# A change to a kernel

A Trainium2 kernel in raw Bass. Each change is traced through the code before it is run; then its result is given, and at the end why.

## The inputs

The reference program's inputs, by name, type and shape:

~~~text
x: float32 [6250, 128]
src: int32 [206250]
dst: int32 [206250]
edge_type_9: int32 [206250]
L0_gnn_W_msg: float32 [128, 128]
L0_gnn_b_msg: float32 [128]
L0_gnn_edge_embed: float32 [9, 128]
L0_gnn_W_ih: float32 [384, 128]
L0_gnn_W_hh: float32 [384, 128]
L0_gnn_b_ih: float32 [384]
L0_gnn_b_hh: float32 [384]
L1_gnn_fc_weight: float32 [128, 128]
L1_gnn_attn: float32 [1, 1, 128]
L1_gnn_eps: float32 [1]
~~~

## The kernel

This version passes the check below. Parts that the changes do not touch are left out, as marked.

~~~python
from contextlib import ExitStack, contextmanager
import concourse.bass as bass
from concourse import mybir
F32 = mybir.dt.float32
F16 = mybir.dt.float16
BF16 = mybir.dt.bfloat16
I32 = mybir.dt.int32
ALU = mybir.AluOpType
ACT = mybir.ActivationFunctionType
AX = mybir.AxisListType
RMAX = bass.bass_isa.ReduceOp.max
P = 128
CHUNK = 7
NC = 4
GROUP = CHUNK * NC
STEP = 4
NS = GROUP // STEP
# ... lines 18 to 20 left out
NODES = P
QUAD = 4
W = 6
CG = P // W
ROWS = CG * W
GB = ROWS // CG
BATCH = 7
RING = 2 * BATCH
CB = 3
GATHERED = 22
# ... lines 31 to 33 left out
def graph_layers(nc, x, src, dst, edge_type, W_msg, b_msg, edge_embed, W_ih, W_hh, b_ih, b_hh,
                 fc_weight, attn, eps, out):
    N, D = x.shape
    E = src.shape[0]
    NT = edge_embed.shape[0]
# ... lines 39 to 43 left out
    NTL = NQ * QUAD
    SPANS = -(-N // P)
    NPAD = NTL * NODES
# ... lines 47 to 49 left out
    BESIDE = GATHERED - 1
    CT = GC * GROUP
    CGN = CT // CG
    NBK = -(-CT // ROWS)
    CTX = NBK * P
    LO = P - NT
    HI = -(-N // LO)
    HW = HI * W
    PW = 3 * D + NT
    XROW = PW + 1
    WIDE = max(NPAD, NTL * D, HI * ROWS, 4 * CTX)
    assert CT == CGN * CG and CGN % 2 == 0 and BESIDE + 2 < CGN // 2 and (2 * CG) % RING == 0 and (2 * CG) % CB == 0
    assert N + P <= NPAD + 1 and HW <= 512 and PW <= 512 and NBK <= 16 and 3 * CTX <= NTL * D
    assert N * 2203 < 2 ** 24 and all(n * 2203 >> 18 == n // LO for n in range(N))
    rows = nc.dram_tensor("rows", [NPAD, 2 * D], F32).ap()
    parts = nc.dram_tensor("parts", [NPAD, 3 * D], BF16).ap()
    first_of = nc.dram_tensor("first_of", [1, P * KW], I32).ap()
    column_of = nc.dram_tensor("column_of", [1, P * KW], I32).ap()
    first_row = nc.dram_tensor("first_row", [1, P * KW], F32).ap()
# ... lines 69 to 74 stand in the diff
    with ExitStack() as whole:
        def sb(name, shape, dt, ctx=whole):
            return ctx.enter_context(nc.sbuf_tensor(name, shape, dt))
        def psum(name, shape, dt, ctx):
            return ctx.enter_context(nc.psum_tensor(name, shape, dt))
        def sem(name):
            return whole.enter_context(nc.semaphore(name))
        nodes = sb("nodes", [NODES, NTL, D], F32)
        work = sb("work", [P, WIDE], F32)
        sums = sb("sums", [P, max(NPAD, 4 * CTX)], F32)
        small_rows = sb("small_rows", [P, max(NPAD, HI * D)], F32)
        counts = small_rows[0:NT, :]
# ... lines 87 to 91 left out
        ident = sb("ident", [P, P], F32)
        ident_b = sb("ident_b", [P, P], BF16)
        wT = sb("wT", [P, 8, D], F32)
        table = sb("table", [NT, D], F32)
# ... lines 96 to 99 left out
        c_x = sb("c_x", [NODES, 1], F32)
        ones = sb("ones", [P, 1], F32)
        rdeg = sb("rdeg", [NODES, NTL], F32)
        stats = sb("stats", [NODES, QUAD, 6], F32)
        moments = sb("moments", [NODES, NTL, 2], F32)
        rstd = sb("rstd", [NODES, NTL], F32)
# ... lines 106 to 111 stand in the diff
            with eng.Fori(0, bodies) as k:
                yield k
        def node_of(eng, k):
            return eng.value_load(first_of[:, bass.ds(k, 1)], min_val=0, max_val=N - 1)
        def column(eng, k):
            return eng.value_load(column_of[:, bass.ds(k, 1)], min_val=0, max_val=TILES - GROUP)
# ... lines 118 to 120 left out
        x_parts = sb("x_parts", [P, HI, XROW], BF16, layer0)
        tab = sb("tab", [P, 3, max(NBK * ROWS, CT + CG)], F16, layer0)
        column_no = sb("column_no", [P, NBK, GB], F32, layer0)
        base_i = sb("base_i", [1, NBK, GB], I32, layer0)
        with ExitStack() as ph:
# ... lines 126 to 164 left out
            unit = sb("unit", [P, NG], F32, ph)
# ... lines 166 to 205 left out
            lo_cut = sem("lo_cut")
# ... lines 207 to 218 left out
            xf, xr = N // LO, N % LO
# ... lines 220 to 222 left out
            with nc.Block() as block:
                @block.sync
                def _(sp):
# ... lines 226 to 240 left out
                    if xr:
                        sp.dma_start(stage[0:xr, xf, :], x[xf * LO:N, :]).then_inc(stage_in[1], 16)
                    sp.wait_ge(pads_done, 3)
                    for tab_i, edges in ((dst_i, dst), (src_i, src), (type_i, edge_type)):
# ... lines 245 to 248 left out
                        at = full * P * GROUP
# ... lines 250 to 253 left out
                        if rl:
                            sp.dma_start(tab_i[rp:rp + 1, full * GROUP:full * GROUP + rl],
                                         edges[at + rp * GROUP:E].rearrange("(p j) -> p j", p=1)
# ... lines 257 to 263 left out
                    sp.dma_start(dst_left[CT:TILES, :].rearrange("t e -> (t e)").rearrange("(g p j) -> p g j", p=P,
                                                                                       j=GROUP),
                                 dst_t[:, CT:TILES].rearrange("p (g j) -> p g j", j=GROUP)).then_inc(left_out, 16)
                    sp.dma_start(dst_rows, dst_t[:]).then_inc(dst_out, 16)
# ... lines 268 to 273 stand in the diff
                    sp.wait_ge(left_out, 16 * (2 + (br > 0)))
                    sp.wait_ge(dst_out, 48)
                    sp.wait_ge(tables_out, 48)
                @block.gpsimd
                def _(pool):
# ... lines 279 to 282 left out
                    pool.memset(ident[:], 0.0).then_inc(zeroed, 1)
# ... lines 284 to 288 left out
                    pool.affine_select(out=head_of[:], in_=head_of[:], compare_op=ALU.not_equal, fill=1.0, base=0,
                                       pattern=[[-CG, GB], [0, CG]], channel_multiplier=1).then_inc(heads_done, 1)
# ... lines 291 to 304 left out
                def _(act):
# ... lines 306 to 327 left out
                    def cut_high(i):
                        b0, b1 = half_b[i]
                        act.wait_ge(stage_in[i], 16 * (1 + (i == 1 and xr > 0)))
                        act.copy(x_parts[0:LO, b0:b1, 0:D], stage[0:LO, b0:b1, :]).then_inc(hi_cut, 1)
                    def cut_mid(i):
                        b0, b1 = half_b[i]
                        act.wait_ge(rest_cut, i + 1)
                        act.copy(x_parts[0:LO, b0:b1, D:2 * D], stage[0:LO, b0:b1, :]).then_inc(mid_cut, 1)
                    act.wait_ge(w_turned, 8)
                    act.copy(wT[:, 0:4, :], w_ps[:, 0:4, :]).then_inc(w_copied, 1)
                    act.copy(wT[:, 4:8, :], w_ps[:, 4:8, :]).then_inc(w_copied, 1)
# ... lines 339 to 347 left out
                def _(pe):
# ... lines 349 to 354 left out
                    for i in range(8):
                        pe.transpose(w_ps[:, i, :], raw[:, i, :], ident[:]).then_inc(w_turned, 1)
# ... lines 357 to 366 left out
                    for g in range(GB):
                        mm = pe.matmul(small_ps[0:ROWS, 256 + g * NBK:256 + (g + 1) * NBK],
                                       spread_of[0:ROWS, g, :, :].rearrange("p t d -> p (t d)"),
                                       from_head[0:ROWS, :], start=True, stop=True)
                    mm.then_inc(head_summed, 1)
# ... lines 372 to 378 left out
                def _(dve):
# ... lines 380 to 400 left out
                    dve.scalar_tensor_tensor(out=row_f[:, 1:2], in0=row_i[:, 1:2], scalar=-float(W),
                                             in1=row_f[:, 0:1], op0=ALU.mult, op1=ALU.add).then_inc(coding, 1)
# ... lines 403 to 405 left out
                    dve.tensor_copy(x_parts[:, :, 3 * D:PW],
                                    ident[:, LO:P].unsqueeze(1).to_broadcast([P, HI, NT])).then_inc(parts_set, 1)
# ... lines 408 to 422 left out
                    dve.scalar_tensor_tensor(out=low_f, in0=high_i, scalar=-float(LO), in1=src_w,
                                             op0=ALU.mult, op1=ALU.add).then_inc(low_done, 1)
# ... lines 425 to 434 left out
                    dve.scalar_tensor_tensor(out=code_0, in0=high_i, scalar=float(W), in1=near,
                                             op0=ALU.mult, op1=ALU.add).then_inc(coding, 1)
# ... lines 437 to 460 left out
                    for i, (b0, b1) in enumerate(half_b):
                        dve.wait_ge(hi_cut, i + 1)
                        dve.tensor_tensor(stage[0:LO, b0:b1, :], stage[0:LO, b0:b1, :],
                                          x_parts[0:LO, b0:b1, 0:D], ALU.subtract).then_inc(rest_cut, 1)
# ... lines 465 to 479 left out
                    dve.tensor_tensor(far[:], far[:], dst_t[:, last], ALU.add).then_inc(prep, 1)
# ... lines 481 to 485 left out
                    for i, (b0, b1) in enumerate(half_b):
                        dve.wait_ge(mid_cut, i + 1)
                        dve.tensor_tensor(x_parts[0:LO, b0:b1, 2 * D:3 * D], stage[0:LO, b0:b1, :],
                                          x_parts[0:LO, b0:b1, D:2 * D], ALU.subtract).then_inc(lo_cut, 1)
# ... lines 490 to 495 left out
                    dve.tensor_tensor(span_f[:], ext_all[:, NG:2 * NG], ext_all[:, 0:NG], ALU.add).then_inc(prep, 1)
# ... lines 497 to 501 left out
                    dve.tensor_scalar(nwin[:], win_i[:], 1.0, None, ALU.add).then_inc(prep, 1)
                    dve.wait_ge(prep, 7)
                    dve.tensor_tensor_scan(upto[:], unit[:], nwin[:], 0.0, ALU.mult, ALU.add).then_inc(prep, 1)
# ... lines 505 to 522 left out
                    dve.tensor_reduce(of_k[:, 0, :], past[:], AX.X, ALU.add).then_inc(prep, 1)
# ... lines 524 to 528 left out
                    dve.tensor_reduce(of_k[:, 1, :], prod[:], AX.X, ALU.add).then_inc(prep, 1)
                    dve.wait_ge(prep, 15)
                    dve.tensor_reduce(of_k[:, 2, :], past[:], AX.X, ALU.add).then_inc(prep, 1)
                    dve.wait_ge(prep, 17)
                    dve.tensor_tensor(of_k[:, 2, :], k_f[:], of_k[:, 2, :], ALU.subtract).then_inc(prep, 1)
                    dve.tensor_scalar(of_k[:, 1, :], of_k[:, 1, :], low[:, 0:1], None, ALU.add).then_inc(prep, 1)
                    dve.wait_ge(prep, 19)
                    dve.scalar_tensor_tensor(out=first_k[:], in0=of_k[:, 2, :], scalar=float(P), in1=of_k[:, 1, :],
                                             op0=ALU.mult, op1=ALU.add).then_inc(prep, 1)
# ... lines 538 to 540 left out
                    dve.tensor_scalar(first_k[:], first_k[:], float(N - 1), None, ALU.min).then_inc(tables_done, 1)
# ... lines 542 to 544 left out
                    dve.scalar_tensor_tensor(out=first_k[:], in0=last_past[:], scalar=FAR, in1=first_k[:],
                                             op0=ALU.mult, op1=ALU.add).then_inc(tables_done, 1)
        with layer0 as ph:
            cols_sb = work[:, 0:HI * ROWS].bitcast(BF16).rearrange("p (u h c) -> p u h c", u=2, c=ROWS)
            left = sb("left", [P, RING, P], BF16, ph)
            right = sb("right", [P, RING, HW], BF16, ph)
            now = sb("now", [P, 2, 3, CG], F32, ph)
            turned_s = sb("turned_s", [P, 2, PW], F32, ph)
            place = sb("place", [P, 2, P], F32, ph)
# ... lines 554 to 570 stand in the diff
            now_done = sem("now_done")
            made = sem("made")
            counted = sem("counted")
            c_copied = sem("c_copied")
            applied = sem("applied")
            s_copied = sem("s_copied")
            place_done = sem("place_done")
# ... lines 578 to 583 stand in the diff
            body_taken = sem("body_taken")
            idx_in = [sem(f"idx_in0_{c}") for c in range(NC)]
# ... lines 586 to 601 stand in the diff
                trips = eng.value_load(trips_i[0:1, 0:1], min_val=1, max_val=2 * MAXB)
                with eng.Fori(0, trips) as k:
                    yield k
            @contextmanager
            def every_rest(eng):
                trips = eng.value_load(rest_i[0:1, 0:1], min_val=1, max_val=2 * MAXB)
                with eng.Fori(0, trips) as k:
                    yield k
# ... lines 610 to 621 stand in the diff
                    with every_left(sp) as k:
                        at_body = sp.snap(body, min_val=0, max_val=P * KW - 1)
                        col = column(sp, at_body)
                        sp.wait_ge(body_taken, k + 1)
                        sp.sem_inc(body_begun, 1)
                        sp.dma_start(dst_now[:], dst_left[bass.ds(col, GROUP), :].rearrange("t e -> (t e)")
                                     .rearrange("(p j) -> p j", j=GROUP)).then_inc(body_in, 16)
                        sp.dma_start(type_now[:], type_rows[:, bass.ds(col, GROUP)]).then_inc(body_in, 16)
                        sp.dma_start(first_now[:], first_row[:, bass.ds(at_body, 1)].to_broadcast([P, 1])
                                     ).then_inc(body_in, 16)
                        sp.dma_start(at_now[0:1, 0:1], first_of[:, bass.ds(at_body, 1)]).then_inc(body_in, 16)
                        for c in range(NC):
                            sp.wait_ge(summed, NC * k + c + 1)
                            sp.sem_inc(body_begun, 1)
                            sp.dma_start(idx[:, c, :], src_rows[:, bass.ds(col + c * CHUNK, CHUNK)]
                                         ).then_inc(idx_in[c], 16)
# ... lines 638 to 656 stand in the diff
                def _(dve):
                    def columns_of(g, h):
                        dve.tensor_copy(now[:, h, :, :], tab[:, :, bass.ds(CG * g, CG)]).then_inc(now_done, 1)
                    def add_group(g, at):
                        dve.wait_ge(posted, g + 3)
                        dve.wait_ge(added, 2 * g + 2)
                        dve.tensor_tensor(sums[:, bass.ds(at, P)], sums[:, bass.ds(at, P)], out_ps[:, 0:P], ALU.add
                                          ).then_inc(added, 1)
                        dve.tensor_tensor(counts[:, bass.ds(at, P)], counts[:, bass.ds(at, P)],
                                          out_ps[0:NT, P:2 * P], ALU.add).then_inc(added, 1)
                    def place_of(g, h):
                        dve.tensor_scalar(place[0:ROWS, h, :], iota_f[0:ROWS, :],
                                          column_no[0:ROWS, :, :].rearrange("p b g -> p (b g)")[:, bass.ds(g, 1)],
                                          None, ALU.is_equal).then_inc(place_done, 1)
                    def base_of(g):
                        return dve.value_load(base_i[:].rearrange("o b g -> o (b g)")[:, bass.ds(g, 1)],
                                              min_val=0, max_val=N - 1)
                    def begin_body(j, now_at):
                        dve.wait_ge(body_in, 64 * j + 64)
                        dve.wait_ge(hot_done, NC * j + 1)
                        dve.tensor_scalar(dl[:], dst_now[:], first_now[:], None, ALU.subtract).then_inc(dl_done, 1)
                        dve.sem_inc(body_begun, 1)
                        dve.reg_mov(now_at, dve.value_load(at_now[0:1, 0:1], min_val=0, max_val=N - 1))
                    def make_hot(j, c):
                        if c == 0:
# ... lines 682 to 688 stand in the diff
                            hot[:, c % 2, :, :],
                            iota_f[:].unsqueeze(1).to_broadcast([P, CHUNK, P]),
                            dl[:, c * CHUNK:(c + 1) * CHUNK].unsqueeze(2).to_broadcast([P, CHUNK, P]),
                            ALU.is_equal).then_inc(hot_done, 1)
                        if c == NC - 1:
# ... lines 694 to 706 stand in the diff
                    def make_pair(k, first, beside):
                        for h in range(2):
                            g = 2 * k + h
                            dve.wait_ge(now_done, g + 1)
                            if not (first and h == 0):
                                dve.sem_inc(at_begun, 1)
                            at = None if first else base_of(g - 2)
                            for t in range(CG):
                                n, s = 2 * CG * k + CG * h + t, (CG * h + t) % RING
                                if beside and CG * h + t == 0:
                                    begin_body(k - 1, body_at)
                                if beside and CG * h + t in HOT_AT:
# ... lines 719 to 733 left out
                                if t == 2 * BATCH - 1:
                                    if not (first and h == 0):
                                        dve.wait_ge(made, CG * g)
                                    columns_of(g + 1, 1 - h)
                            if not first:
                                add_group(g - 2, at)
                            if not (first and h == 0):
                                place_of(g - 1, 1 - h)
                    dve.sem_inc(added, 2)
# ... lines 743 to 749 stand in the diff
                    with dve.Fori(1, BESIDE + 1) as k:
                        make_pair(k, False, True)
                    with dve.Fori(BESIDE + 1, PAIRS) as k:
                        make_pair(k, False, False)
# ... lines 754 to 756 left out
                    add_body(BESIDE - 1, dve.snap(last_at, min_val=0, max_val=N - 1), CGN)
                    with every_rest(dve) as k:
                        j = k + BESIDE
                        begin_body(j, body_at)
                        for c in range(NC):
                            make_hot(j, c)
                        add_body(j, dve.snap(body_at, min_val=0, max_val=N - 1), CGN)
                @block.scalar
                def _(act):
                    def copy_sums(g, h):
# ... lines 767 to 787 stand in the diff
                                act.copy(cols_sb[:, h, :, t * W:(t + 1) * W],
                                         c_ps[:, (CG * h + t) % CB, 0:HW].rearrange("p (h d) -> p h d", d=W)
                                         ).then_inc(c_copied, 1)
                                if t == BLOCKS and not first:
# ... lines 792 to 798 stand in the diff
                        drain(k - 1)
                    with act.Fori(BESIDE + 1, PAIRS) as k:
                        copy_pair(k, False, False)
                    copy_sums(CGN - 2, 0)
# ... lines 803 to 810 stand in the diff
                    def apply(g, h, b0, b1):
                        for b in range(b0, b1):
                            mm = pe.matmul(span_ps[0:ROWS, h, 0:PW], cols_sb[:, h, b, :], x_parts[:, b, 0:PW],
                                           start=(b == 0), stop=(b == HI - 1))
                            if b == HI - 1:
                                mm.then_inc(applied, 1)
                    def ready(g):
                        pe.wait_ge(c_copied, CG * g + CG)
                        pe.wait_ge(s_copied, g + 1)
                    def post(g, h):
# ... lines 821 to 825 left out
                                      start=(i == 0), stop=(i == 2))
                        pe.matmul(out_ps[0:NT, P:2 * P], turned_s[0:ROWS, h, 3 * D:PW], place[0:ROWS, h, :],
                                  start=True, stop=True).then_inc(posted, 1)
                    def sum_tile(j, n):
# ... lines 830 to 844 stand in the diff
                            g = 2 * k + h
                            for t in range(CG):
                                n, s = 2 * CG * k + CG * h + t, (CG * h + t) % RING
                                pe.wait_ge(made, n + 1)
                                if not first or CG * h + t >= CB:
                                    pe.wait_ge(c_copied, n - CB + 1)
                                pe.matmul(c_ps[:, (CG * h + t) % CB, 0:HW], left[:, s, :], right[:, s, :],
                                          start=True, stop=True).then_inc(counted, 1)
                                if t >= BLOCKS and not (first and h == 0):
                                    if t == BLOCKS:
                                        ready(g - 1)
# ... lines 856 to 866 stand in the diff
                        count_pair(k, False, False)
                    ready(CGN - 1)
# ... lines 869 to 877 stand in the diff
            z_s = sb("z_s", [P, QN], F32, ph)
            n_s = sb("n_s", [P, QN], F32, ph)
            t_s = sb("t_s", [P, QN], F32, ph)
            d_s = sb("d_s", [P, QN], F32, ph)
            msg_ps = psum("msg_ps", [P, 512], F32, ph)
            r_ps = psum("r_ps", [P, 512], F32, ph)
            z_ps = psum("z_ps", [P, 512], F32, ph)
            i_ps = psum("i_ps", [P, 512], F32, ph)
            h_ps = psum("h_ps", [P, 512], F32, ph)
            xt_ps = psum("xt_ps", [P, 2, 512], F32, ph)
# ... lines 888 to 897 left out
            with nc.Block() as block:
# ... lines 899 to 924 left out
                def _(act):
                    act.sem_inc(xt_copied, 2)
                    for q in range(NQ):
                        act.wait_ge(xt_done, q + 1)
                        act.copy(work[:, q * QN:(q + 1) * QN], xt_ps[:, q % 2, 0:QN]).then_inc(xt_copied, 1)
                    act.sem_inc(msg_copied, 1)
                    act.sem_inc(z_done, 1)
                    with act.Fori(0, NQ) as q:
                        act.wait_ge(msg_done, q + 1)
                        act.wait_ge(gates, 3 * q + 3)
                        act.copy(msg[:], msg_ps[:, 0:QN]).then_inc(msg_copied, 1)
# ... lines 936 to 943 left out
                def _(dve):
                    dve.sem_inc(pre_done, 2)
                    dve.sem_inc(y_done, 4)
                    with dve.Fori(0, NQ) as q:
# ... lines 948 to 950 left out
                        dve.scalar_tensor_tensor(out=t_s[:], in0=h_ps[:, 0:QN], scalar=bhh[:, 2:3], in1=r_s[:],
                                                 op0=ALU.add, op1=ALU.mult).then_inc(pre_done, 1)
                        dve.wait_ge(pre_done, 2 * q + 3)
                        dve.tensor_tensor(t_s[:], t_s[:], i_ps[:, 0:QN], ALU.add).then_inc(pre_done, 1)
# ... lines 955 to 960 left out
                        dve.tensor_tensor(d_s[:], d_s[:], n_s[:], ALU.add).then_inc(y_done, 1)
                        dve.wait_ge(y_done, 4 * q + 7)
                        dve.tensor_tensor(work[:, cols], work[:, cols], d_s[:], ALU.add).then_inc(y_done, 1)
        with ExitStack() as ph:
# ... lines 965 to 971 left out
            with nc.Block() as block:
# ... lines 973 to 983 left out
                def _(act):
                    act.sem_inc(y_copied, 2)
                    for q in range(NQ):
                        act.wait_ge(y_turned, q + 1)
                        act.copy(nodes[:, q * QUAD:(q + 1) * QUAD, :], y_ps[:, q % 2, :, :]).then_inc(y_copied, 1)
# ... lines 989 to 991 left out
                def _(dve):
                    for q in range(NQ):
# ... lines 994 to 996 left out
                        for i in range(QUAD):
                            dve.bn_stats(stats[:, i, :], nodes[:, q * QUAD + i, :]).then_inc(stats_done, 1)
# ... lines 999 to 1002 left out
                    dve.tensor_scalar(rstd[:], moments[:, :, 1], LN_EPS, None, ALU.add).then_inc(spread, 1)
# ... lines 1004 to 1016 left out
        with ExitStack() as ph:
# ... lines 1018 to 1041 left out
            with nc.Block() as block:
# ... lines 1043 to 1067 left out
                def _(pe):
                    pe.sem_inc(p_done, 2)
                    for q in range(NQ):
# ... lines 1071 to 1086 left out
                        for i in range(QUAD):
                            mm = pe.matmul(p_ps[:, b, i, :], f_s[:, b, i * NODES:(i + 1) * NODES], wT[:, 1, :],
                                           start=True, stop=True)
                        mm.then_inc(p_done, 1)
                @block.scalar
                def _(act):
                    act.sem_inc(f_copied, 2)
                    act.sem_inc(p_copied, 2)
                    def copy_quad(h, b):
# ... lines 1096 to 1098 left out
                        act.copy(f_s[:, b, :], f_ps[:, b, 0:QN]).then_inc(f_copied, 1)
# ... lines 1100 to 1102 left out
                        act.copy(split[:, b, :, 0, :], p_ps[:, b, :, :]).then_inc(p_copied, 1)
# ... lines 1104 to 1115 left out
                def _(sp):
# ... lines 1117 to 1119 left out
                    def store_quad(h, b):
# ... lines 1121 to 1123 left out
                        sp.dma_start(rows_q[:, t, D:2 * D], nodes[:, t, :]).then_inc(feat_out, 16)
# ... lines 1125 to 1133 left out
        with ExitStack() as ph:
            got = sb("got1", [P, NS, STEP, 2 * D], F32, ph)
# ... lines 1136 to 1157 left out
            sum_ps = psum("sum_ps1", [P, 512], F32, ph)
# ... lines 1159 to 1166 left out
            hot_done = sem("hot_done1")
# ... lines 1168 to 1183 left out
            with nc.Block() as block:
                @block.sync
                def _(sp):
                    def load_first(k):
                        sp.dma_start(first_t[:], first_row[:, bass.ds(k, 1)].to_broadcast([P, 1])).then_inc(first_in, 16)
# ... lines 1189 to 1192 left out
                    def load_idx(c, col):
                        sp.dma_start(idx1[:, c, :], src_rows[:, bass.ds(col + c * STEP, STEP)]).then_inc(idx_in[c], 16)
# ... lines 1195 to 1205 left out
                    with every_body(sp) as k:
# ... lines 1207 to 1212 left out
                        sp.dma_start(dl_in[:], dst_rows[:, bass.ds(col, GROUP)]).then_inc(body_in, 16)
                        sp.dma_start(first_dl[:], first_row[:, bass.ds(k, 1)].to_broadcast([P, 1])).then_inc(body_in, 16)
                        sp.dma_start(at_now[0:1, 0:1], first_of[:, bass.ds(k, 1)]).then_inc(body_in, 16)
# ... lines 1216 to 1254 left out
                def _(dve):
                    def weigh(c, n):
                        dve.wait_ge(w_done, n + 2)
                        dve.wait_ge(summed, n + 1)
                        for i in range(STEP):
                            at = c * STEP + i
# ... lines 1261 to 1263 left out
                    def add_body(at, k):
                        dve.wait_ge(summed, NS * k + NS)
                        dve.tensor_tensor(sums[:, bass.ds(at, P)], sums[:, bass.ds(at, P)],
                                          sum_ps[:, 0:P], ALU.add).then_inc(added, 1)
                    dve.memset(got[:, NS - LATE:NS, :, D:2 * D], 0.0).then_inc(zeros_set, 1)
                    dve.memset(whot[:, NS - LATE:NS, :, :], 0.0).then_inc(zeros_set, 1)
                    dve.memset(sums[:, 0:NPAD], 0.0).then_inc(zeros_set, 1)
                    dve.memset(w_s[:, NS - 1, :], 0.0).then_inc(zeros_set, 1)
                    dve.memset(one1[:], 1.0).then_inc(zeros_set, 1)
                    dve.tensor_tensor_reduce(pr_s[:, 0, :], ident[:], iota_f[:], -1.0, 0.0,
                                             ALU.mult, ALU.add, pos[:]).then_inc(zeros_set, 1)
# ... lines 1275 to 1283 left out
                    with every_body(dve) as k:
                        for c in range(NS):
# ... lines 1286 to 1290 left out
                            for i in range(STEP):
                                mm = dve.tensor_tensor_reduce(pr_s[:, i, :], el[:, i, :], er[:, i, :], 1.0, 0.0,
                                                              ALU.mult, ALU.add, q_s[:, c, i:i + 1])
                            mm.then_inc(q_done, 1)
                            dve.wait_ge(q_done, n + 1)
                            dve.tensor_tensor(er, el, er, ALU.add).then_inc(s_done, 1)
# ... lines 1297 to 1308 left out
                            for i in range(STEP):
                                mm = dve.tensor_tensor_reduce(l_s[:, i, :], l_s[:, i, :], a_all[:], 1.0, 0.0,
                                                              ALU.mult, ALU.add, e_s[:, c, i:i + 1])
                            mm.then_inc(e_done, 1)
# ... lines 1313 to 1323 left out
                def _(act):
                    def match(c, k):
# ... lines 1326 to 1328 left out
                        act.wait_ge(hot_done, m + 1)
# ... lines 1330 to 1332 left out
                        act.activation(hot_t[:, c, :], apart1[:], ACT.Relu, scale=-1.0, bias=one1[:]
                                       ).then_inc(hot_done, 1)
# ... lines 1335 to 1338 left out
                    act.sem_inc(hot_done, 1)
# ... lines 1340 to 1342 left out
                    for c in range(TURN):
                        act.wait_ge(dst_in[c], 16)
                        act.wait_ge(less_done, 1)
                        act.wait_ge(hot_done, c + 1)
                        act.activation(apart1[:], dst_b[:, c, :], ACT.Abs, bias=less[:]).then_inc(apart_done, 1)
                        act.wait_ge(apart_done, c + 1)
                        act.activation(hot_t[:, c, :], apart1[:], ACT.Relu, scale=-1.0, bias=one1[:]
                                       ).then_inc(hot_done, 1)
# ... lines 1351 to 1364 left out
                def _(pe):
                    def expand(c, k):
# ... lines 1367 to 1369 left out
                        pe.wait_ge(hot_done, m + 2)
                        for i in range(STEP):
                            for part in range(3):
                                mm = pe.matmul(er_ps[:, c, i * D:(i + 1) * D], hot_t[:, c, i * P:(i + 1) * P],
                                               win[:, int(c >= HALF), part, :], start=(part == 0), stop=(part == 2))
                        mm.then_inc(er_done, 1)
                    def sum_rows(c, n):
                        pe.wait_ge(whot_done, n + 3)
                        for i in range(STEP):
                            mm = pe.matmul(sum_ps[:, 0:P], got[:, c, i, D:2 * D], whot[:, c, i, :],
                                           start=(c == 0 and i == 0), stop=(c == NS - 1 and i == STEP - 1))
                        mm.then_inc(summed, 1)
# ... lines 1382 to 1399 left out
        with ExitStack() as ph:
# ... lines 1401 to 1414 left out
            with nc.Block() as block:
# ... lines 1416 to 1429 left out
                def _(dve):
                    dve.sem_inc(steps, 1)
                    for q in range(NQ):
# ... lines 1433 to 1439 left out
                        dve.scalar_tensor_tensor(out=nodes[:, t, :], in0=nodes[:, t, :], scalar=c_x[:],
                                                 in1=mean_s[:], op0=ALU.mult, op1=ALU.add).then_inc(steps, 1)
                        dve.wait_ge(steps, S * q + 3)
                        for i in range(QUAD):
                            dve.bn_stats(stats[:, i, :], nodes[:, q * QUAD + i, :]).then_inc(steps, 1)
# ... lines 1445 to 1448 left out
                    dve.tensor_scalar(rstd[:], moments[:, :, 1], LN_EPS, None, ALU.add).then_inc(spread, 1)
# ... lines 1450 to 1459 left out
                def _(sp):
                    n = 0
                    starts = sorted(range(0, ft, 4), key=lambda t: t - (HERE if t >= HERE else 0))
                    for at in starts:
                        m = min(4, ft - at)
                        if at >= HERE:
                            sp.wait_ge(finished_pool, at - HERE + m)
                        else:
                            sp.wait_ge(finished, at + m)
                        sp.dma_start(out[at * NODES:(at + m) * NODES, :].rearrange("(t p) f -> p t f", p=NODES),
                                     nodes[:, at:at + m, :]).then_inc(stored, 16)
                        n += 1
                    if fr:
                        if ft >= HERE:
                            sp.wait_ge(finished_pool, ft - HERE + 1)
                        else:
                            sp.wait_ge(finished, ft + 1)
                        sp.dma_start(out[ft * NODES:N, :], nodes[0:fr, ft, :]).then_inc(stored, 16)
# ... lines 1478 to 1496 left out
~~~

## The check

Each version is built for the chip and then run in the instruction-level simulator with its race detector on. The run must end, and the outputs must be finite and agree with the reference within bounds. A version can fail by a data race, a semaphore race, a deadlock, NaN or inf, wrong values, a read of memory that it has not written, or a refusal by the build. The simulator fills memory that was never written with NaN and refuses most reads of bytes that still belong to an earlier tile.

## Change 1, to the kernel above

~~~diff
--- before.py
+++ after.py
@@ -69,6 +69,7 @@
     dst_rows = nc.dram_tensor("dst_rows", [P, TILES], F32).ap()
     NBT = -(-TILES // P)
     dst_row = nc.dram_tensor("dst_row", [1, NBT * P * P], F32).ap()
+    x_rows = nc.dram_tensor("x_rows", [N, 3 * D], BF16).ap()
     src_rows = nc.dram_tensor("src_rows", [P, TILES], I32).ap()
     type_rows = nc.dram_tensor("type_rows", [P, TILES], F16).ap()
     dst_left = nc.dram_tensor("dst_left", [TILES, P], F32).ap()
@@ -106,6 +107,7 @@
         dl = sb("dl", [P, GROUP], F32)
         idx = sb("idx", [P, NC, CHUNK], I32)
         chunk_begun = sem("chunk_begun")
+        x_out = sem("x_out")
         @contextmanager
         def every_body(eng):
             bodies = eng.value_load(bodies_i[0:1, 0:1], min_val=1, max_val=MAXB)
@@ -268,6 +270,11 @@
                     sp.dma_start(src_rows, src_i[:]).then_inc(dst_out, 16)
                     sp.wait_ge(kind_cut, 1)
                     sp.dma_start(type_rows, type_h[:]).then_inc(dst_out, 16)
+                    sp.wait_ge(lo_cut, 2)
+                    sp.dma_start(x_rows[0:xf * LO, :].rearrange("(b p) f -> p b f", p=LO),
+                                 x_parts[0:LO, 0:xf, 0:3 * D]).then_inc(x_out, 16)
+                    if xr:
+                        sp.dma_start(x_rows[xf * LO:N, :], x_parts[0:xr, xf, 0:3 * D]).then_inc(x_out, 16)
                     sp.wait_ge(tables_done, 3)
                     for to, table_k in ((first_of, first_ki), (column_of, column_ki), (first_row, first_k)):
                         sp.dma_start(to.rearrange("o (p w) -> (o p) w", w=KW), table_k[:]).then_inc(tables_out, 16)
@@ -554,17 +561,15 @@
             c_ps = psum("c_ps", [P, CB, 512], F32, ph)
             span_ps = psum("span_ps", [P, 2, 512], F32, ph)
             out_ps = psum("out_ps", [P, 512], F32, ph)
-            got = sb("got0", [P, NC, CHUNK, D], F32, ph)
-            hot = sb("hot0", [P, 2, CHUNK, P], F32, ph)
-            hot_b = sb("hot_b", [P, 2, CHUNK, P], BF16, ph)
-            kind = sb("kind", [P, 2, CHUNK, NT], BF16, ph)
+            got = sb("got0", [P, NC, CHUNK, PW], BF16, ph)
+            hot = sb("hot0", [P, 2, CHUNK, P], BF16, ph)
+            body_s = sb("body_s", [P, PW], F32, ph)
             dst_now = sb("dst_now", [P, GROUP], F32, ph)
             type_now = sb("type_now", [P, GROUP], F16, ph)
             first_now = sb("first_now", [P, 1], F32, ph)
             at_now = sb("at_now", [P, 1], I32, ph)
-            acc_s = sb("acc_s", [P, 2, P], F32, ph)
             sum_ps = psum("sum_ps", [P, 512], F32, ph)
-            cnt_ps = psum("cnt_ps", [P, 512], F32, ph)
+            body_ps = psum("body_ps", [P, 512], F32, ph)
             zeroed0 = sem("zeroed0")
             nodes_set = sem("nodes_set")
             nodes_in = sem("nodes_in")
@@ -578,6 +583,7 @@
             posted = sem("posted")
             added = sem("added0")
             body_added = sem("body_added")
+            body_posted = sem("body_posted")
             at_begun = sem("at_begun")
             body_in = sem("body_in")
             body_begun = sem("body_begun")
@@ -586,16 +592,14 @@
             gathered = [sem(f"gathered0_{c}") for c in range(NC)]
             dl_done = sem("dl_done0")
             hot_done = sem("hot_done0")
-            hot_cast = sem("hot_cast")
             summed = sem("summed0")
             drained = sem("drained")
             ft, fr = N // NODES, N % NODES
             PAIRS = CGN // 2
             POST, BLOCKS = 5, 2
-            TILE_AT = {3 + 38 * n // GROUP: n for n in range(GROUP)}
+            TILE_AT = {5 + 36 * n // GROUP: n for n in range(GROUP)}
             HOT_AT = {1 + 10 * c: c for c in range(NC)}
-            CAST_AT = {10 * c: c for c in range(NC)}
-            ADD_AT = 2 * CG - RING
+            POST_AT, ADD_AT = 2, 2 * CG - RING
             assert max(TILE_AT) < 2 * CG and len(TILE_AT) == GROUP
             @contextmanager
             def every_left(eng):
@@ -610,12 +614,6 @@
             with nc.Block() as block:
                 @block.sync
                 def _(sp):
-                    sp.wait_ge(nodes_set, 1)
-                    if ft:
-                        sp.dma_start(nodes[:, 0:ft, :], x[0:ft * NODES, :].rearrange("(t p) f -> p t f", p=NODES)
-                                     ).then_inc(nodes_in, 16)
-                    if fr:
-                        sp.dma_start(nodes[0:fr, ft, :], x[ft * NODES:N, :]).then_inc(nodes_in, 16)
                     body, bodies, tmp = (sp.alloc_register(f"{name}_left") for name in ("body", "bodies", "tmp"))
                     sp.reg_mov(body, sp.value_load(skip_i[0:1, 0:1], min_val=1, max_val=MAXB))
                     sp.reg_mov(bodies, sp.value_load(bodies_i[0:1, 0:1], min_val=1, max_val=MAXB))
@@ -638,19 +636,26 @@
                         sp.reg_alu(body, body, 1, op=ALU.add)
                         sp.reg_alu(tmp, body, bodies, op=ALU.is_lt)
                         sp.reg_alu(body, body, tmp, op=ALU.mult)
+                    sp.wait_ge(nodes_set, 1)
+                    if ft:
+                        sp.dma_start(nodes[:, 0:ft, :], x[0:ft * NODES, :].rearrange("(t p) f -> p t f", p=NODES)
+                                     ).then_inc(nodes_in, 16)
+                    if fr:
+                        sp.dma_start(nodes[0:fr, ft, :], x[ft * NODES:N, :]).then_inc(nodes_in, 16)
                     sp.wait_ge(nodes_in, 16 * ((ft > 0) + (fr > 0)))
                 @block.gpsimd
                 def _(pool):
                     pool.memset(nodes[:, ft:NTL, :], 0.0).then_inc(nodes_set, 1)
                     pool.memset(sums[:, 0:NPAD], 0.0).then_inc(zeroed0, 1)
                     pool.memset(counts[:, 0:NPAD], 0.0).then_inc(zeroed0, 1)
+                    pool.wait_ge(x_out, 16 * (1 + (xr > 0)))
                     with every_left(pool) as k:
                         for c in range(NC):
                             pool.wait_ge(idx_in[c], 16 * k + 16)
                             pool.sem_inc(chunk_begun, 1)
                             for i in range(CHUNK):
                                 pool.indirect_dma_start(
-                                    got[:, c, i, :], None, x,
+                                    got[:, c, i, 0:3 * D], None, x_rows,
                                     bass.IndirectOffsetOnAxis(ap=idx[:, c, i:i + 1], axis=0)
                                 ).then_inc(gathered[c], 16)
                 @block.vector
@@ -682,7 +687,7 @@
                             dve.wait_ge(dl_done, j + 1)
                         dve.wait_ge(summed, NC * j + c + NC - 1)
                         dve.tensor_tensor(
-                            kind[:, c % 2, :, :],
+                            got[:, c, :, 3 * D:PW],
                             type_now[:, c * CHUNK:(c + 1) * CHUNK].unsqueeze(2).to_broadcast([P, CHUNK, NT]),
                             iota_f[:, 0:NT].unsqueeze(1).to_broadcast([P, CHUNK, NT]), ALU.is_equal)
                         dve.tensor_tensor(
@@ -694,13 +699,13 @@
                             dve.wait_ge(hot_done, NC * j + NC + 1)
                             dve.sem_inc(body_taken, 1)
                     def add_body(j, at, groups):
-                        dve.wait_ge(drained, j + 2)
+                        dve.wait_ge(body_posted, j + 3)
                         dve.wait_ge(added, 2 * groups + 2)
                         dve.wait_ge(body_added, 2 * j + 4)
-                        dve.tensor_tensor(sums[:, bass.ds(at, P)], sums[:, bass.ds(at, P)], acc_s[:, 0, :], ALU.add
+                        dve.tensor_tensor(sums[:, bass.ds(at, P)], sums[:, bass.ds(at, P)], body_ps[:, 0:P], ALU.add
                                           ).then_inc(body_added, 1)
-                        dve.tensor_tensor(counts[:, bass.ds(at, P)], counts[:, bass.ds(at, P)], acc_s[0:NT, 1, :],
-                                          ALU.add).then_inc(body_added, 1)
+                        dve.tensor_tensor(counts[:, bass.ds(at, P)], counts[:, bass.ds(at, P)],
+                                          body_ps[0:NT, P:2 * P], ALU.add).then_inc(body_added, 1)
                     body_at, last_at = dve.alloc_register("body_at"), dve.alloc_register("last_at")
                     dve.reg_mov(body_at, 0)
                     dve.reg_mov(last_at, 0)
@@ -743,7 +748,7 @@
                     dve.sem_inc(body_added, 2)
                     dve.sem_inc(body_taken, 1)
                     dve.sem_inc(hot_done, 1)
-                    dve.memset(acc_s[:], 0.0).then_inc(zeroed0, 1)
+                    dve.memset(body_s[:], 0.0).then_inc(zeroed0, 1)
                     columns_of(0, 0)
                     make_pair(0, True, False)
                     dve.wait_ge(zeroed0, 3)
@@ -767,21 +772,15 @@
                         act.wait_ge(applied, g + 1)
                         act.wait_ge(posted, g + 1)
                         act.copy(turned_s[0:ROWS, h, :], span_ps[0:ROWS, h, 0:PW]).then_inc(s_copied, 1)
-                    def cast_hot(j, c):
-                        act.wait_ge(hot_done, NC * j + c + 2)
-                        act.copy(hot_b[:, c % 2, :, :], hot[:, c % 2, :, :]).then_inc(hot_cast, 1)
                     def drain(j):
                         act.wait_ge(summed, NC * j + NC + NC)
-                        act.wait_ge(body_added, 2 * j + 4)
-                        act.copy(acc_s[:, 0, :], sum_ps[:, 0:P])
-                        act.copy(acc_s[0:NT, 1, :], cnt_ps[0:NT, 0:P]).then_inc(drained, 1)
+                        act.wait_ge(body_posted, j + 2)
+                        act.copy(body_s[:], sum_ps[:, 0:PW]).then_inc(drained, 1)
                     def copy_pair(k, first, beside):
                         for h in range(2):
                             g = 2 * k + h
                             for t in range(CG):
                                 n = 2 * CG * k + CG * h + t
-                                if beside and CG * h + t in CAST_AT:
-                                    cast_hot(k - 1, CAST_AT[CG * h + t])
                                 act.wait_ge(counted, n + 1)
                                 if t == 0 and not first:
                                     act.wait_ge(applied, g - 1)
@@ -792,7 +791,6 @@
                                     copy_sums(g - 2, h)
                     act.sem_inc(s_copied, 2)
                     act.sem_inc(drained, 1)
-                    act.sem_inc(hot_cast, 1)
                     copy_pair(0, True, False)
                     with act.Fori(1, BESIDE + 1) as k:
                         copy_pair(k, False, True)
@@ -803,8 +801,6 @@
                     copy_sums(CGN - 1, 1)
                     with every_rest(act) as k:
                         j = k + BESIDE
-                        for c in range(NC):
-                            cast_hot(j, c)
                         drain(j)
                 @block.tensor
                 def _(pe):
@@ -830,15 +826,21 @@
                         c, i = n // CHUNK, n % CHUNK
                         if i == 0:
                             pe.wait_ge(gathered[c], 16 * CHUNK * j + 16 * CHUNK)
-                            pe.wait_ge(hot_cast, NC * j + c + 2)
+                            pe.wait_ge(hot_done, NC * j + c + 2)
                         if n == 0:
                             pe.wait_ge(drained, j + 1)
-                        pe.matmul(cnt_ps[0:NT, 0:P], kind[:, c % 2, i, :], hot_b[:, c % 2, i, :],
-                                  start=(n == 0), stop=(n == GROUP - 1))
-                        mm = pe.matmul(sum_ps[:, 0:P], got[:, c, i, :], hot[:, c % 2, i, :],
+                        mm = pe.matmul(sum_ps[:, 0:PW], hot[:, c % 2, i, :], got[:, c, i, :],
                                        start=(n == 0), stop=(n == GROUP - 1))
                         if i == CHUNK - 1:
                             mm.then_inc(summed, 1)
+                    def post_body(j):
+                        pe.wait_ge(drained, j + 2)
+                        pe.wait_ge(body_added, 2 * j + 4)
+                        for i in range(3):
+                            pe.matmul(body_ps[:, 0:P], body_s[:, i * D:(i + 1) * D], ident[:],
+                                      start=(i == 0), stop=(i == 2))
+                        pe.matmul(body_ps[0:NT, P:2 * P], body_s[:, 3 * D:PW], ident[:],
+                                  start=True, stop=True).then_inc(body_posted, 1)
                     def count_pair(k, first, beside):
                         steps = CG - BLOCKS
                         for h in range(2):
@@ -856,11 +858,15 @@
                                     apply(g - 1, 1 - h, HI * (t - BLOCKS) // steps, HI * (t - BLOCKS + 1) // steps)
                                 if t == POST and not first:
                                     post(g - 2, h)
+                                if beside and CG * h + t == POST_AT:
+                                    post_body(k - 2)
                                 if beside and CG * h + t in TILE_AT:
                                     sum_tile(k - 1, TILE_AT[CG * h + t])
                     pe.sem_inc(posted, 2)
                     pe.sem_inc(summed, NC)
+                    pe.sem_inc(body_posted, 1)
                     count_pair(0, True, False)
+                    pe.wait_ge(zeroed0, 3)
                     with pe.Fori(1, BESIDE + 1) as k:
                         count_pair(k, False, True)
                     with pe.Fori(BESIDE + 1, PAIRS) as k:
@@ -869,9 +875,11 @@
                     apply(CGN - 1, 1, 0, HI)
                     post(CGN - 2, 0)
                     post(CGN - 1, 1)
+                    post_body(BESIDE - 1)
                     with every_rest(pe) as k:
                         for n in range(GROUP):
                             sum_tile(k + BESIDE, n)
+                        post_body(k + BESIDE)
         with ExitStack() as ph:
             msg = sb("msg", [P, QN], F32, ph)
             r_s = sb("r_s", [P, QN], F32, ph)
~~~

### Trace

1. The diff, hunk by hunk.
 - New DRAM `x_rows` [N, 3D] BF16 and semaphore `x_out`.
 - SP, first block: waits `lo_cut` 2, then stores `x_parts[..., 0:3*D]` to `x_rows`.
 - `got` becomes BF16 [P, NC, CHUNK, PW], `hot` becomes BF16, `body_s` replaces `acc_s`, and `hot_b` and `kind` go. PSUM `body_ps` replaces `cnt_ps`.
 - Semaphore `body_posted` is added, `hot_cast` removed. `TILE_AT` and `POST_AT` change.
 - SP loads of `nodes` move behind the body loop.
 - Pool waits `x_out` and gathers from `x_rows`.
 - DVE writes the type one-hot into `got[:, c, :, 3*D:PW]`. `add_body` reads `body_ps` after `body_posted`.
 - ACT loses `cast_hot`; `drain` copies `sum_ps[:, 0:PW]` to `body_s`.
 - PE: `sum_tile` is one matmul with swapped operands, and `post_body` is new.

2. Who writes `x_rows` before the gather? `xf, xr = N // LO, N % LO`, and the stage load puts row xf*LO+p in `stage[p, xf]`, so the view "(b p) f -> p b f" with p=LO matches. The last rows go through `x_parts[0:xr, xf, ...]`. All N rows are covered. The high, middle and low columns: the low write waits `mid_cut`, whose copy waits `rest_cut`, whose subtract waits `hi_cut`. Hence `lo_cut` 2 implies both halves of all three parts.

3. Can SP's new `lo_cut` wait block DVE? SP next waits `tables_done` 3, which DVE increments after both `lo_cut` increments in its own program order. Nothing SP issues lies between the two waits except the new stores. No cycle is added.
 Pool waits `x_out` for `16 * (1 + (xr > 0))`, every increment of the two stores. The Trainium skill's DMA page says data has landed only at the full count, and this wait has it. `x_parts` belongs to `layer0`, so the phase end does not free it under the store.

4. Shapes. The assert `n * 2203 >> 18 == n // LO` gives LO = 119 (262144/2203 = 118.99), so NT = 9 and PW = 3*128+9 = 393 with D = 128. `sum_ps[:, 0:393]` is 1572 bytes, inside a 2 KiB bank. Banks: `c_ps` 3, `span_ps` 2, `out_ps` 1, `sum_ps` 1, `body_ps` 1, so 8 as before.
 SBUF per partition: old 14336+7168+3584+252+1024 = 26364; new 22008+3584+1572 = 27164. Growth is 800 bytes; no total can be formed from the printed lines.
 The odd row of 393 BF16 puts some rows 2 bytes off a 4-byte boundary. The skill's SBUF page asks only for alignment to the element size. Legal.

5. The tile matmul: lhsT `hot` [edge, node], rhs `got` [edge, 393], both BF16, output [node, 393]. The sum over edges of hi+mid+lo and of the type one-hot is what is wanted, with nodes on partitions. `hot` holds 0 or 1, exact in BF16. Each `got` row is filled by gather (0:384) and by DVE (384:393), disjoint bytes.
 Are both complete when PE reads? `gathered[c]` at 16*7*(j+1) covers the seven gathers; `hot_done` at `NC*j+c+2` covers the one-hot. The type write has no increment but stands before the `hot` write on the strict FIFO VectorE queue, whose completion is counted.

6. Reuse with `cast_hot` gone. `summed` starts at 4. `make_hot(j, c)` waits 4j+c+3: chunk ordinal m raises it to m+5, so m = 4j+c-2 is done, the former user of `hot` slot c%2. The type columns in `got[:, c]` were last read by ordinal 4(j-1)+c, earlier still. For gathers, SP waits `summed >= NC*k+c+1` before loading idx: at k=1, c=0 that is 5, chunk 0 of body 0 finished. Pool follows `idx_in`. Closed.

7. The `post_body` counters. PE starts `body_posted` at 1, ACT `drained` at 1, DVE `body_added` at 2.
 - Trip k=1: `post_body(-1)` waits `drained` 1 and `body_added` 2, both initial, and multiplies zeroed `body_s`; `body_posted` becomes 2. The memset is ordered by `pe.wait_ge(zeroed0, 3)`, met only by two Pool memsets and this one.
 - `add_body(-1)` waits `body_posted` 2 and adds zeros; `body_added` 4.
 - `drain(0)` waits `summed` 8 and `body_posted` 2, so it overwrites `body_s` after its reader; `drained` 2.
 - Trip k=2: `post_body(0)` waits 2 and 4; `body_posted` 3. `add_body(0)` waits 3.
 - k=BESIDE posts BESIDE-2; the tail posts BESIDE-1 and DVE adds it. Each rest trip continues with `post_body(k + BESIDE)`.
 The bounds agree at every trip.

8. Can PE at step 2 of trip k hang? It needs `drained` k, from `drain(k-2)` at the end of ACT trip k-1. That needs all counts and tiles of PE trip k-1, already issued, and `post_body(k-3)` in that trip. The three counts of trip k ahead of the post need `c_copied` up to 42k, all copied in ACT trip k-1. No dependency runs back to the post.
 DVE adds at step 28, after step 2. Tiles: starts of chunks at 5, 14, 23, 32, and last at 5+36*27//28 = 39 < 42. `HOT_AT` 1, 11, 21, 31 precedes each start. Step 21 needs chunk 0 ended (step 12), step 31 chunk 1 (step 21); PE can reach those with what DVE has made.

9. PSUM overlaps. `sum_ps`: tile 0 of body j waits `drained` j+1, so ACT's read is over; `drain` waits all four chunks. `body_ps`: PE waits `body_added` 2j+4, both adds of the former body; DVE waits the last matmul's increment. The second group's `start=True` clears flags in the bank, but the skill's PSUM page says bits are cleared, not data, and the first group has ended. Orientation: lhsT [node, D] times `ident` gives [D, node], the layout of `sums`; the last nine columns give [NT, node] for `counts`. Both operands are F32.

10. The moved `nodes` loads: the wait on `nodes_set` moves along, and SP still waits `nodes_in` at the end. Neither the gather nor the applied products read `nodes`, since they take `x_rows` and `x_parts`. Lines 719 to 733, with the call of `add_body`, are left out and unchanged; the `j` convention fits the counters in step 7.

11. Weighing: no fault survives. The riskiest new access is the gather from `x_rows`, closed by `pool.wait_ge(x_out, 16 * (1 + (xr > 0)))`; next is `body_s`, closed by `act.wait_ge(body_posted, j + 2)`. The forecast is a pass, with small doubt over unseen lines and the space total.

Verdict before the run: it passes the check (chance of passing: 86 in 100).

### Result

The version failed with a data race.

~~~text
RaceCondition: Single-core race (core 0)
WRITE(got0) without proper synchronization with prior op WRITE(got0) that updates gathered0_0 to 32, but this WRITE only waited on gathered0_0 >= 0. The prior op is SDMA packets on SWDGE queue 0 (qPoolDynamic) engines 0,1,2,3,4,5,6,7,8,9,10,11,12,13,14,15 (#1 on engine 0).
The two writes touch different bytes of one aligned 4-byte SBUF block, which the hardware read-modify-writes as a unit.
Prior Instruction I-488 :  PL DMACopy out=[dt.bfloat16@got0_set+393:[[11004, 128], [1, 384]]] in=[dt.bfloat16@x_rows_set:[[384, 6250], [1, 384]], dt.int32@idx_set+1:[[28, 128], [1, 1]], R[Pool_last_index_486]] queue=qPoolDynamic mode=Copy oob_is_err=True cce_op=AluOpType.bypass single_packet=False ant_dge_precooked=False  update:S[gathered0_0]+=16
Current Instruction I-749 : DVE TensorTensor wait:S[summed0]>=R[DVE_tmp_746] out=[dt.bfloat16@got0_set+384:[[11004, 128], [393, 7], [1, 9]]] in=[dt.float16@type_now_set:[[28, 128], [1, 7], [0, 9]], dt.float32@iota_f_set:[[128, 128], [0, 7], [1, 9]]] op=AluOpType.is_equal 
~~~

## Trying a fix

The prior write is the gather for c = 0, i = 1, which raises `gathered0_0` to 32. It starts at element 393, byte 786. The current write, the type one-hot, waits on `summed0` only. Its first row covers elements 384 to 392, ending with bytes 784 and 785. Bytes 784 to 787 form one block. The change set this off by putting both writers into `got` with a row of PW = 393. In odd rows, element 383 and the first type column share a block too. Step 5 counted disjoint bytes and missed this. The repair tried here is to keep the two writers in separate blocks. An even row pitch, `XROW`, does so at every row and chunk boundary; a wait on the gathers would tie DVE to them. The matmul must skip the padding.

~~~diff
--- before.py
+++ after.py
@@ -562,5 +562,5 @@
             span_ps = psum("span_ps", [P, 2, 512], F32, ph)
             out_ps = psum("out_ps", [P, 512], F32, ph)
-            got = sb("got0", [P, NC, CHUNK, PW], BF16, ph)
+            got = sb("got0", [P, NC, CHUNK, XROW], BF16, ph)
             hot = sb("hot0", [P, 2, CHUNK, P], BF16, ph)
             body_s = sb("body_s", [P, PW], F32, ph)
@@ -830,5 +830,5 @@
                         if n == 0:
                             pe.wait_ge(drained, j + 1)
-                        mm = pe.matmul(sum_ps[:, 0:PW], hot[:, c % 2, i, :], got[:, c, i, :],
+                        mm = pe.matmul(sum_ps[:, 0:PW], hot[:, c % 2, i, :], got[:, c, i, 0:PW],
                                        start=(n == 0), stop=(n == GROUP - 1))
                         if i == CHUNK - 1:
~~~

With a pitch of 394, every row starts on a 4-byte boundary, the gather ends at byte 768 of it, and the type columns start there. Element 392 shares its block only with padding, which nobody reads because the matmul stops at PW. The new cost is 56 bytes per partition, with no printed space total to compare against. No wait or count changes. A fault that this race hid, or one in left-out lines, remains the main doubt. Chance of passing: 85 in 100.

The patched version passed the check.

The run confirms that an even pitch with the matmul cut at `PW` meets the check, though not on a chip. It cures the seam conflict without adding order, so DVE and the gathers may still overlap; it gives up 56 bytes per partition.

## Why change 1 failed

The message gives the rule: hardware read-modify-writes an aligned 4-byte SBUF block as a unit, so these two unordered writers, a DMA and a compute engine, may not share one. Before the change `kind` was a separate buffer and `got` held whole F32 words. Harm on a chip is unclear: the Trainium skill's SBUF page reports exact BF16 DMA writes at 2 bytes past a 4-byte boundary, a measurement that does not settle two concurrent writers.

The trace in hindsight. Step 5 went wrong: "Each `got` row is filled by gather (0:384) and by DVE (384:393), disjoint bytes." The bytes are disjoint, but the step took that as enough for two writers that may share a 4-byte block. Only the reader's waits on `gathered[c]` and `hot_done` were checked. The order between the two writers was never asked.

Step 4 had the fact in hand, "The odd row of 393 BF16 puts some rows 2 bytes off a 4-byte boundary", and closed it with "Legal" on the element-alignment rule. That rule judges one access alone; it does not order two writers in one word.

The code showed the rest. `make_hot` waits on `summed`, and at c = 0 on `dl_done`, before the type write, while the gathers wait on `idx_in`. `XROW = PW + 1`, the row length of `x_parts`, offered an even pitch that the patched version could take over.

Step 11's claim that no fault survives falls with step 5. The deciding step that holds is 6, on reuse: it orders each gather after the readers of the former body, but not against the type write of its own body.

To carry over. When a change lets two unordered writers, a DMA and a compute engine, fill neighbouring bytes of SBUF, compute the byte address of every seam, between columns and between rows. Where a seam between a DMA's bytes and a compute engine's falls inside an aligned 4-byte block, order the writers or move the seam to a block boundary. With 2-byte elements, an odd row length puts every second row start in the middle of a block.
